# A change to a kernel

A Trainium2 kernel in Tile for eight cores. Each change is traced through the code before it is run; then its result is given, and at the end why.

## The inputs

From the reference program:

~~~python
kernel_name = 'mk_xattn_seq_d1_seqx_r4_30b351'
~~~

The reference program's inputs, by name, type and shape, before any split over the cores:

~~~text
x: bfloat16 [128, 128, 320]
ctx_2048: bfloat16 [128, 128, 512]
L0_xattn_to_q_w: bfloat16 [320, 320]
L0_xattn_to_k_w: bfloat16 [512, 320]
L0_xattn_to_v_w: bfloat16 [512, 320]
L0_xattn_to_k_object_w: bfloat16 [512, 320]
L0_xattn_to_v_object_w: bfloat16 [512, 320]
L0_xattn_to_k_others_w: bfloat16 [512, 320]
L0_xattn_to_v_others_w: bfloat16 [512, 320]
L0_xattn_to_k_ip_w: bfloat16 [512, 320]
L0_xattn_to_v_ip_w: bfloat16 [512, 320]
L0_xattn_to_out_w: bfloat16 [320, 320]
L0_xattn_to_out_b: bfloat16 [320]
~~~

## The kernel

This version passes the check below.

~~~python
from concourse import mybir, bass
from concourse.libnrt import get_dma_mask_from_physical, logical_to_physical_core_id, PhysicalAddress
from concourse.masks import make_identity
P = 128
BF = mybir.dt.bfloat16
F32 = mybir.dt.float32
AF = mybir.ActivationFunctionType
ALU = mybir.AluOpType
AX = mybir.AxisListType
NB, S, C, CA, H, D = 16, 128, 320, 512, 20, 16
SEGS = [(0, 77), (77, 81), (81, 85), (85, 128)]
PFX = "L0_xattn_to_"
WK = ["k_w", "k_object_w", "k_others_w", "k_ip_w"]
WV = ["v_w", "v_object_w", "v_others_w", "v_ip_w"]
NCHUNK = 8
PER = NB // NCHUNK
NLAND = 4
MANUAL = {mybir.EngineType.SP, mybir.EngineType.Pool, mybir.EngineType.PE, mybir.EngineType.Activation, mybir.EngineType.DVE}
def input_shard_spec():
    return {}
def kernel(tc, ins, outs):
    nc = tc.nc
    x, ctx = ins["x"], ins["ctx_2048"]
    out = outs[0]
    ov = out.rearrange("b q c -> q b c")
    w = {k[len(PFX):]: v for k, v in ins.items() if k.startswith(PFX)}
    NG = NB // 4
    with (
        tc.sbuf_pool(name="const", bufs=1) as const,
        tc.sbuf_pool(name="big", bufs=1) as big,
        tc.sbuf_pool(name="work", bufs=2) as work,
        tc.psum_pool(name="ps", bufs=2) as ps,
    ):
        wq = const.tile([P, 6, C], BF, name="wq")
        wkv = [const.tile([P, 4, 6 * P], BF, name=f"wkv{s}") for s in range(4)]
        wo = const.tile([P, 3, C], BF, name="wo")
        bias = const.tile([P, C], BF, name="bias")
        xTs = [big.tile([P, 5, 256], BF, name=f"xT{g}") for g in range(NG)]
        cTs = [big.tile([P, 4, 512], BF, name=f"cT{g}") for g in range(NG)]
        vaug = [big.tile([P, 4, 4, H, D + 1], BF, name=f"vaug{i}") for i in range(2)]
        st = [big.tile([P, 4, H, D + 1], BF, name=f"st{i}") for i in range(2)]
        mine = [big.tile([P, PER, C], BF, name=f"mine{j}") for j in range(NCHUNK)]
        land = [big.tile([P, 7, PER, C], BF, name=f"land{j}") for j in range(NLAND)]
        ident = const.tile([P, P], BF, name="ident")
        mk = const.tile([P, 4], F32, name="mk")
        me = const.tile([P, 1], F32, name="me")
        mo = const.tile([P, 1], F32, name="mo")
        spsum = ps.tile([P, 4, 512], F32, name="s", tag="s", bufs=1)
        pid = nc.sync.partition_id()
        def load_xT(g):
            src = x[bass.ds(pid * NB + 4 * g, 4)].rearrange("b (i t) c -> (b i) (t c)", t=2)
            nc.sync.dma_start_transpose(out=xTs[g][:], in_=src)
        def load_cT(g):
            nc.sync.dma_start_transpose(out=cTs[g][:], in_=ctx[bass.ds(pid * NB + 4 * g, 4)].rearrange("b s c -> (b s) c"))
        def load_xn(g):
            xn = work.tile([P, 4, C], BF, name="xn")
            nc.sync.dma_start(out=xn[:], in_=x[bass.ds(pid * NB + 4 * g, 4)].rearrange("b q c -> q b c"))
            return xn
        def load_k(eng, s):
            eng.dma_start(out=wkv[s][:, :, 0:C], in_=w[WK[s]].rearrange("(k p) c -> p k c", p=P))
        def load_v(eng, s):
            eng.dma_start(out=wkv[s][:, :, C:2 * C], in_=w[WV[s]].rearrange("(k p) c -> p k c", p=P))
        qw, ow = w["q_w"], w["out_w"]
        nc.scalar.dma_start(out=wq[:, 0:2, :], in_=qw[0:256].rearrange("(k p) c -> p k c", p=P))
        nc.scalar.dma_start(out=wq[0:64, 2, :], in_=qw[256:320])
        nc.scalar.dma_start(out=wq[64:128, 3, :], in_=qw[0:64])
        nc.scalar.dma_start(out=wq[:, 4:6, :], in_=qw[64:320].rearrange("(k p) c -> p k c", p=P))
        load_k(nc.scalar, 0)
        load_xT(0)
        load_cT(0)
        load_k(nc.scalar, 3)
        load_k(nc.scalar, 1)
        load_k(nc.scalar, 2)
        load_v(nc.scalar, 0)
        load_v(nc.sync, 3)
        load_v(nc.sync, 1)
        load_v(nc.sync, 2)
        nc.scalar.dma_start(out=wo[:, 0:2, :], in_=ow[0:256].rearrange("(k p) c -> p k c", p=P))
        nc.scalar.dma_start(out=wo[0:64, 2, :], in_=ow[256:320])
        nc.scalar.dma_start(out=wo[64:128, 2, :], in_=ow[256:320])
        nc.scalar.dma_start(out=bias[:], in_=w["out_b"][:].unsqueeze(0).to_broadcast([P, C]))
        for g in range(1, NG):
            load_xT(g)
            load_cT(g)
        nc.vector.memset(wq[64:128, 2, :], 0.0)
        nc.vector.memset(wq[0:64, 3, :], 0.0)
        nc.gpsimd.memset(mk[:], 1.0)
        nc.gpsimd.affine_select(out=mk[:], in_=mk[:], pattern=[[-32, 4]], compare_op=ALU.is_ge, fill=0.0, base=0, channel_multiplier=1)
        nc.gpsimd.affine_select(out=mk[:], in_=mk[:], pattern=[[32, 4]], compare_op=ALU.is_ge, fill=0.0, base=15, channel_multiplier=-1)
        nc.vector.tensor_reduce(out=me[:], in_=mk[:], axis=AX.X, op=ALU.add)
        nc.vector.tensor_scalar(mo[:], me[:], -1.0, 1.0, ALU.mult, ALU.add)
        make_identity(nc, ident[:])
        nc.vector.memset(vaug[0][:], 0.0)
        nc.vector.memset(st[0][:, :, :, D:D + 1], 1.0)
        nc.vector.memset(st[1][:, :, :, D:D + 1], 1.0)
        nc.gpsimd.memset(vaug[1][:], 0.0)
        for s in (0, 3, 1, 2):
            nc.gpsimd.tensor_copy(wkv[s][:, :, 704:768], wkv[s][:, :, 256:320])
        for s in (0, 3, 1, 2):
            nc.gpsimd.tensor_copy(wkv[s][:, :, 640:704], wkv[s][:, :, 320:384])
        def misc(shape, dt=F32):
            return ps.tile(shape, dt, name="m", tag="m")
        def proj(g, res):
            xT, cT = xTs[g], cTs[g]
            q = work.tile([P, 5, 256], BF, name="q")
            ke = work.tile([P, 5, 256], BF, name="ke")
            ko = work.tile([P, 5, 256], BF, name="ko")
            kr = work.tile([P, 3, 512], BF, name="kr")
            va, s1 = vaug[g % 2], st[g % 2]
            res[g] = (q, ke, ko, va)
            ks = {0: [(0, 0), (1, 1), (2, 2)], 1: [(3, 2), (4, 3), (5, 4)]}
            cv = cT[:].rearrange("p k (b s) -> p k b s", b=4)
            def kvproj(col, half=None):
                pk = misc([P, 4, 128])
                for s, (a, b) in enumerate(SEGS):
                    if half is None:
                        for k in range(4):
                            nc.tensor.matmul(pk[:, :, a:b], lhsT=wkv[s][:, k, col:col + 128], rhs=cv[:, k, :, a:b],
                                             start=k == 0, stop=k == 3)
                    else:
                        for z in range(2):
                            for k in range(4):
                                nc.tensor.matmul(pk[:, 2 * z:2 * z + 2, a:b], lhsT=wkv[s][:, k, half[z]:half[z] + 128],
                                                 rhs=cv[:, k, 2 * z:2 * z + 2, a:b], start=k == 0, stop=k == 3)
                return pk[:].rearrange("p b s -> p (b s)")
            for m in range(2):
                pq = misc([P, 512])
                for par in range(2):
                    for n, (kw, kx) in enumerate(ks[par]):
                        nc.tensor.matmul(pq[:, par * 256:par * 256 + 256], lhsT=wq[:, kw, m * 128:m * 128 + 128],
                                         rhs=xT[:, kx, :], start=n == 0, stop=n == 2)
                nc.vector.tensor_copy(q[:, 2 * m:2 * m + 2, :].rearrange("p z (b i t) -> p t (z b) i", b=2, t=2),
                                      pq[:].rearrange("p (t b i) -> p t b i", t=2, b=4))
                yield
            pq = misc([P, 256])
            for par in range(2):
                for n, (kw, kx) in enumerate(ks[par]):
                    for z in range(2):
                        nc.tensor.matmul(pq[64 * z:64 * z + 64, par * 128:par * 128 + 128], lhsT=wq[:, kw, 256:320],
                                         rhs=xT[:, kx, z * 128:z * 128 + 128], start=n == 0, stop=n == 2)
            nc.vector.tensor_copy(q[:, 4, :].rearrange("p (b i t) -> p t b i", b=2, t=2),
                                  pq[:].rearrange("p (t b i) -> p t b i", t=2, b=2))
            yield
            for m in range(2):
                pk = kvproj(128 * m)
                for dst, msk in ((ke, me), (ko, mo)):
                    nc.scalar.activation(dst[:, 2 * m:2 * m + 2, :].rearrange("p z f -> p (z f)"), pk, AF.Copy, scale=msk[:])
                yield
            pk = kvproj(256, (256, 640))
            nc.vector.tensor_scalar(ke[0:64, 4, :], pk[0:64, 0:256], me[0:64], None, ALU.mult)
            nc.scalar.activation(ko[0:64, 4, :], pk[0:64, 0:256], AF.Copy, scale=mo[0:64])
            nc.vector.tensor_scalar(ke[64:128, 4, :], pk[64:128, 256:512], me[64:128], None, ALU.mult)
            nc.scalar.activation(ko[64:128, 4, :], pk[64:128, 256:512], AF.Copy, scale=mo[64:128])
            nc.scalar.copy(kr[64:128, 0, 0:256], pk[64:128, 0:256])
            nc.scalar.copy(kr[0:64, 0, 256:512], pk[0:64, 256:512])
            yield
            for m in range(2):
                pk = kvproj(384 + 128 * m)
                nc.scalar.copy(kr[:, 1 + m], pk)
                yield
            for b in range(4):
                tv = misc([P, C], BF)
                rr = slice(64, 128) if b < 2 else slice(0, 64)
                nc.tensor.transpose(tv[:, 0:64], kr[rr, 0, b * 128:b * 128 + 128], ident[rr, rr])
                nc.tensor.transpose(tv[:, 64:192], kr[:, 1, b * 128:b * 128 + 128], ident[:])
                nc.tensor.transpose(tv[:, 192:320], kr[:, 2, b * 128:b * 128 + 128], ident[:])
                nc.vector.tensor_copy(s1[:, b, :, 0:D], tv[:].rearrange("p (h d) -> p h d", d=D))
                if b % 2:
                    if b == 3:
                        for s, (lo, hi) in enumerate(SEGS):
                            nc.sync.dma_start(out=va[lo:hi, :, s], in_=s1[lo:hi])
                    yield
        res, pts, xbs, ots, ons, tps = {}, {}, {}, {}, {}, {}
        def s_unit(i):
            p, u = divmod(i, 5)
            g, z = divmod(p, 2)
            q, ke, ko, va = res[g]
            sp = spsum[:, :, 256 * (i % 2):256 * (i % 2) + 256]
            for e, kk in enumerate((ke, ko)):
                for r in range(4):
                    rr = slice(32 * r, 32 * r + 32)
                    if u == 2:
                        row, c0 = 4, z * 128
                    else:
                        row, c0 = 2 * (u % 3 if u < 2 else u - 3) + (u > 2), z * 128
                    nc.tensor.matmul(sp[:, r, e * 128:e * 128 + 128], lhsT=kk[rr, row, c0:c0 + 128],
                                     rhs=q[rr, row, c0:c0 + 128], start=True, stop=True, tile_position=(32 * r, 0))
            pt = work.tile([P, 4, 256], BF, name="pt", bufs=6)
            nc.scalar.activation(pt[:], sp, AF.Exp, scale=0.25)
            pts[i] = pt
        def pv(p, n, gi):
            g, z = divmod(p, 2)
            b = z + 2 * n
            va = res[g][3]
            if gi == 0:
                ons[p, n] = (work.tile([P, 4, C], BF, name="on"), work.tile([P, 4 * H], F32, name="rl"))
            on, rl = ons[p, n]
            h0, nh = ((0, 7), (7, 7), (14, 6))[gi]
            o = ps.tile([P, 7, 4, D + 1], F32, name="o", tag="o")
            for j in range(nh):
                h = h0 + j
                if h < 16:
                    r, e = (h % 8) // 2, h % 2
                    pt = pts[5 * p + 3 * n + h // 8]
                else:
                    r, e = 2 * n + (h - 16) // 2, h % 2
                    pt = pts[5 * p + 2]
                nc.tensor.matmul(o[:, j], lhsT=pt[:, r, e * 128:e * 128 + 128], rhs=va[:, b, :, h, :], start=True, stop=True)
            rv = rl[:, 4 * h0:4 * (h0 + nh)].rearrange("p (h s) -> p h s", s=4)
            nc.vector.reciprocal(rv, o[:, 0:nh, :, D])
            nc.vector.tensor_tensor(on[:].rearrange("p s (h d) -> p h s d", d=D)[:, h0:h0 + nh],
                                    o[:, 0:nh, :, 0:D], rv.unsqueeze(3).to_broadcast([P, nh, 4, D]), ALU.mult)
            if gi == 2:
                t2 = work.tile([P, 2, C], BF, name="t2")
                nc.gpsimd.tensor_tensor(t2[:], on[:, 0:2], on[:, 2:4], ALU.add)
                os_ = work.tile([P, C], BF, name="os")
                nc.gpsimd.tensor_tensor(os_[:], t2[:, 0], t2[:, 1], ALU.add)
                ons[p, n] = os_
        def trans(p):
            tp = misc([P, 5, 128], BF)
            for n in range(2):
                os_ = ons[p, n]
                for m in range(2):
                    nc.tensor.transpose(tp[:, 2 * n + m], os_[:, m * 128:m * 128 + 128], ident[:])
                nc.tensor.transpose(tp[64 * n:64 * n + 64, 4], os_[:, 256:320], ident[:])
            ot = work.tile([P, 5, 128], BF, name="ot")
            nc.vector.tensor_copy(ot[:], tp[:])
            ots[p] = ot
        def oproj(p):
            g, z = divmod(p, 2)
            ot = ots[p]
            for n in range(2):
                po = misc([P, C])
                rr = slice(64 * n, 64 * n + 64)
                nc.tensor.matmul(po[:], lhsT=ot[:, 2 * n], rhs=wo[:, 0], start=True, stop=False)
                nc.tensor.matmul(po[:], lhsT=ot[:, 2 * n + 1], rhs=wo[:, 1], start=False, stop=False)
                nc.tensor.matmul(po[:], lhsT=ot[rr, 4], rhs=wo[rr, 2], start=False, stop=True)
                nc.vector.tensor_tensor(mine[p][:, n], po[:], xbs[g][1][:, z + 2 * n], ALU.add)
        def residual_load(g):
            xbs[g] = (load_xn(g), work.tile([P, 4, C], F32, name="xb"))
        def residual(g, z):
            xn, xb = xbs[g]
            nc.gpsimd.tensor_tensor(xb[:, z:z + 3:2], xn[:, z:z + 3:2], bias[:].unsqueeze(1).to_broadcast([P, 2, C]), ALU.add)
        def obatches(r, j):
            b0 = r * NB + 4 * (j // 2) + j % 2
            return ov[:, b0:b0 + 3:2, :]
        def oothers(j, n):
            return out.rearrange("(r b) q c -> q r b c", r=8)[:, 1:8, 4 * (j // 2) + j % 2 + 2 * n, :]
        def exchange(cc, j, first):
            l, sem = land[j % NLAND], cc.sems[j % NLAND]
            for arm in tc.SwitchCoreId([mybir.EngineType.Pool, mybir.EngineType.SP], n=256):
                r = arm.logical % 8
                if r == 0:
                    if first:
                        cc.wait_entry_barrier(synchronizes=[])
                    nc.sync.dma_start(out=obatches(0, j), in_=mine[j][:])
                    cc.wait_inc(sem, 80, acquire=[l[:]])
                    for n in range(2):
                        nc.sync.dma_start(out=oothers(j, n), in_=l[:, :, n])
                else:
                    ph = logical_to_physical_core_id(arm.logical - r, arm.pa.node_id, trn_type="TRN2")
                    pa = PhysicalAddress.from_phys(ph)
                    mask = get_dma_mask_from_physical(arm.pa.phys, ph)
                    cc.remote_dma(l[:, r - 1], mine[j][:], remote_sem=sem,
                                  pid=pa.pnc, routing_id=pa.rid, dma_engine_mask=mask)
        NP = 2 * NG
        todo = {}
        def at(i, f, *a):
            todo.setdefault(i, []).append((f, a))
        for p in range(NP):
            b = 5 * p
            for u in range(5):
                at(b + u, s_unit, b + u)
            for n, gi, k in ((0, 0, 2), (0, 1, 3), (0, 2, 4), (1, 0, 5), (1, 1, 6), (1, 2, 6)):
                at(b + k, pv, p, n, gi)
            at(b + 8, residual, p // 2, p % 2)
            at(b + 9, trans, p)
            at(b + 10, oproj, p)
        last = max(todo)
        for _ in proj(0, res):
            pass
        residual_load(0)
        def gather(cc, j, first):
            at(min(5 * j + 14, last), exchange, cc, j, first)
        feed = iter(())
        def run(lo, hi):
            nonlocal feed
            for i in range(lo, hi):
                if i % 10 == 0 and i // 10 + 1 < NG:
                    feed = proj(i // 10 + 1, res)
                    residual_load(i // 10 + 1)
                for f, a in todo.get(i, ()):
                    f(*a)
                next(feed, None)
        sched = tc.manual_schedule(engines=MANUAL)
        sched.__enter__()
        cut = 5 * 3 + 15
        run(0, 10)
        for g in range(NG):
            nc.gpsimd.tensor_copy(land[0][0:1, 0, 0, g:g + 1], xTs[g][0:1, 4, 0:1])
            nc.gpsimd.tensor_copy(land[0][0:1, 0, 1, g:g + 1], cTs[g][0:1, 3, 0:1])
        with tc.collective(replica_groups=[list(range(8))], shared_outs=[l[:] for l in land], sems=NLAND, alternate_barrier_sems=True) as cc:
            for j in range(NLAND):
                gather(cc, j, j == 0)
            run(10, cut)
        with tc.collective(replica_groups=[list(range(8))], shared_outs=[l[:] for l in land], sems=NLAND, alternate_barrier_sems=True) as cc:
            for j in range(NLAND, NCHUNK):
                gather(cc, j, j == NLAND)
            run(cut, last + 1)
        sched.__exit__(None, None, None)
~~~

## The check

Each version is built for the chip and then run in the instruction-level simulator with its race detector on. The run must end, and the outputs must be finite and agree with the reference within bounds. A version can fail by a data race, a semaphore race, a deadlock, NaN or inf, wrong values, a read of memory that it has not written, or a refusal by the build. The simulator fills memory that was never written with NaN and refuses most reads of bytes that still belong to an earlier tile. Tile gives a tile its slot at its first write; tiles of one tag take their slots in the order in which the code first writes them, while other ready work may be reordered; a deadlock over slots is found when the kernel is built.

## Change 1, to the kernel above

~~~diff
--- before.py
+++ after.py
@@ -15,6 +15,7 @@
 NCHUNK = 8
 PER = NB // NCHUNK
 NLAND = 4
+SEND, STORE = 12, 16
 MANUAL = {mybir.EngineType.SP, mybir.EngineType.Pool, mybir.EngineType.PE, mybir.EngineType.Activation, mybir.EngineType.DVE}
 def input_shard_spec():
     return {}
@@ -68,20 +69,16 @@
         load_k(nc.scalar, 0)
         load_xT(0)
         load_cT(0)
-        load_k(nc.scalar, 3)
-        load_k(nc.scalar, 1)
-        load_k(nc.scalar, 2)
-        load_v(nc.scalar, 0)
-        load_v(nc.sync, 3)
-        load_v(nc.sync, 1)
-        load_v(nc.sync, 2)
-        nc.scalar.dma_start(out=wo[:, 0:2, :], in_=ow[0:256].rearrange("(k p) c -> p k c", p=P))
-        nc.scalar.dma_start(out=wo[0:64, 2, :], in_=ow[256:320])
-        nc.scalar.dma_start(out=wo[64:128, 2, :], in_=ow[256:320])
-        nc.scalar.dma_start(out=bias[:], in_=w["out_b"][:].unsqueeze(0).to_broadcast([P, C]))
-        for g in range(1, NG):
-            load_xT(g)
-            load_cT(g)
+        for i in (3, 1, 2):
+            load_k(nc.sync, i)
+        for i in (0, 3, 1, 2):
+            load_v(nc.sync, i)
+        load_xT(1)
+        load_cT(1)
+        nc.sync.dma_start(out=wo[:, 0:2, :], in_=ow[0:256].rearrange("(k p) c -> p k c", p=P))
+        nc.sync.dma_start(out=wo[0:64, 2, :], in_=ow[256:320])
+        nc.sync.dma_start(out=wo[64:128, 2, :], in_=ow[256:320])
+        nc.sync.dma_start(out=bias[:], in_=w["out_b"][:].unsqueeze(0).to_broadcast([P, C]))
         nc.vector.memset(wq[64:128, 2, :], 0.0)
         nc.vector.memset(wq[0:64, 3, :], 0.0)
         nc.gpsimd.memset(mk[:], 1.0)
@@ -246,23 +243,27 @@
             return ov[:, b0:b0 + 3:2, :]
         def oothers(j, n):
             return out.rearrange("(r b) q c -> q r b c", r=8)[:, 1:8, 4 * (j // 2) + j % 2 + 2 * n, :]
-        def exchange(cc, j, first):
-            l, sem = land[j % NLAND], cc.sems[j % NLAND]
-            for arm in tc.SwitchCoreId([mybir.EngineType.Pool, mybir.EngineType.SP], n=256):
+        ENG = [mybir.EngineType.Pool, mybir.EngineType.SP]
+        def send(cc, j, first):
+            for arm in tc.SwitchCoreId(ENG, n=256):
                 r = arm.logical % 8
                 if r == 0:
                     if first:
                         cc.wait_entry_barrier(synchronizes=[])
                     nc.sync.dma_start(out=obatches(0, j), in_=mine[j][:])
-                    cc.wait_inc(sem, 80, acquire=[l[:]])
-                    for n in range(2):
-                        nc.sync.dma_start(out=oothers(j, n), in_=l[:, :, n])
                 else:
                     ph = logical_to_physical_core_id(arm.logical - r, arm.pa.node_id, trn_type="TRN2")
                     pa = PhysicalAddress.from_phys(ph)
                     mask = get_dma_mask_from_physical(arm.pa.phys, ph)
-                    cc.remote_dma(l[:, r - 1], mine[j][:], remote_sem=sem,
+                    cc.remote_dma(land[j % NLAND][:, r - 1], mine[j][:], remote_sem=cc.sems[j % NLAND],
                                   pid=pa.pnc, routing_id=pa.rid, dma_engine_mask=mask)
+        def store(cc, j):
+            l = land[j % NLAND]
+            for arm in tc.SwitchCoreId(ENG, n=256):
+                if arm.logical % 8 == 0:
+                    cc.wait_inc(cc.sems[j % NLAND], 80, acquire=[l[:]])
+                    for n in range(2):
+                        nc.sync.dma_start(out=oothers(j, n), in_=l[:, :, n])
         NP = 2 * NG
         todo = {}
         def at(i, f, *a):
@@ -277,24 +278,31 @@
             at(b + 9, trans, p)
             at(b + 10, oproj, p)
         last = max(todo)
+        sched = tc.manual_schedule(engines=MANUAL)
+        sched.__enter__()
         for _ in proj(0, res):
             pass
-        residual_load(0)
+        for g in range(2, NG):
+            load_xT(g)
+            load_cT(g)
+            residual_load(g - 2)
         def gather(cc, j, first):
-            at(min(5 * j + 14, last), exchange, cc, j, first)
+            at(min(5 * j + SEND, last), send, cc, j, first)
+            at(min(5 * j + STORE, last), store, cc, j)
         feed = iter(())
         def run(lo, hi):
             nonlocal feed
             for i in range(lo, hi):
                 if i % 10 == 0 and i // 10 + 1 < NG:
                     feed = proj(i // 10 + 1, res)
-                    residual_load(i // 10 + 1)
+                    if i:
+                        residual_load(i // 10 + 1)
+                n = {0: 4, 1: 3}.get(i % 10, 1) if i < 10 else 1
                 for f, a in todo.get(i, ()):
                     f(*a)
-                next(feed, None)
-        sched = tc.manual_schedule(engines=MANUAL)
-        sched.__enter__()
-        cut = 5 * 3 + 15
+                for _ in range(n):
+                    next(feed, None)
+        cut = 5 * (NLAND - 1) + STORE + 1
         run(0, 10)
         for g in range(NG):
             nc.gpsimd.tensor_copy(land[0][0:1, 0, 0, g:g + 1], xTs[g][0:1, 4, 0:1])
~~~

### Trace

1. The hunks in order.
   - New constants `SEND, STORE = 12, 16`.
   - Loads: `wkv`, `wo` and `bias` move to the SP queue. `load_xT(1)` and `load_cT(1)` come early, and groups 2 and 3 leave this place.
   - `exchange` splits into `send` (the entry barrier wait, rank 0's own store and the remote DMAs) and `store` (`wait_inc` 80 on `cc.sems[j % NLAND]`, reads of `land`, two stores).
   - `manual_schedule` now opens before `proj(0, res)`. Loads of groups 2 and 3 and `residual_load(0)`, `residual_load(1)` follow it (tags `xn`, `xb`).
   - `gather` puts `send` at 5j+12 and `store` at 5j+16.
   - `run` skips `residual_load` at i=0 and advances `feed` 4, 3, then 1 times. `cut` becomes 32.

2. Loads. `wkv[s][:, :, 0:C]` is still written for s=0 on the scalar queue and for 3, 1, 2 on SP, and V for all four on SP. `wo` keeps its three pieces, with both halves of row 2. `bias` is written before `residual` reads it at i=8. All DMA transposes still issue from SP, so no second transposing stream appears, which the Trainium skill's DMA page would call silent corruption. Groups 2 and 3 are traced before `run(0, 10)`, and so before `proj(2)` at i=10 and before the small Pool copies that read `xTs[g]` and `cTs[g]`. Every byte has a writer ahead of its reader.

3. `feed` pace. `proj` yields 2+1+2+1+2+2 = 10 times. For i=0..9 the calls are 4+3+8 = 15, so `proj(1)` is drained by i=5 and `next(feed, None)` absorbs the rest. Its q, ke, ko and kr tiles are the second of two buffers. Its `va` is `vaug[1]`, first read by `pv` of p=2 at i=12. For `proj(2)` at i=10 the q slot is that of q(0), last read by `s_unit(9)` at i=9. Its `va` DMA into `vaug[0]` is issued at i=19, after the last `pv` of p=1 at i=11. This part closes.

4. Does `send(j)` read `mine[j]` before it is written? `oproj(j)` stands at 5j+10 and `send(j)` at 5j+12. For j=7, 47 is clamped to last=45, where `oproj(7)` was appended earlier. At 45 the list is oproj(7), store(6), send(7), store(7): right order.

5. The cut. `store(3)` is at 31 and `cut` = 5*3+16+1 = 32, so the first collective holds i=10..31 and all four of its stores. `send(4)` is at 32, inside the second. Each collective uses each of its four semaphores once, with one wait of 80, the constant of the passing version; the seven senders and their masks are unchanged by the split. `land[0]` is refilled by j=4 only in the second collective, after `store(0)` at 16. The semaphore side holds.

6. Tag `xn`, two slots. The writers in order are xn(0) and xn(1) before the run, xn(2) at i=10 and xn(3) at i=20. The line is `nc.sync.dma_start(out=xn[:], ...)` on SP. xn(2) takes the slot of xn(0). The readers of xn(0) are `residual(0, 0)` at i=8 and `residual(0, 1)` at b+8 with p=1, which is i=13, both on `nc.gpsimd`. So the SP instruction at i=10 needs a Pool instruction traced at i=13.

7. Was this forward need harmless before? There, `exchange(0)` was at 14. Between 10 and 13 Pool had only its own arithmetic (`t2`, `os_`), and nothing tied Pool to SP. For xn(3), at i=20, the slot of xn(1) is freed by p=3, b+8 = 23; the old exchanges were at 19 and 24, both outside 20..23. The old positions therefore leave both windows free, and each engine's queue in its own order could still progress.

8. The new positions. `send(0)` is at 12, inside the window 10..13. `store(1)` is at 5+16 = 21 and `send(2)` at 10+12 = 22, both inside the window 20..23. Each is a `tc.SwitchCoreId(ENG, n=256)` with ENG holding both Pool and SP.

9. Does the switch close a cycle? Pool and SP are both in `MANUAL`, so each keeps traced order. SP order: xn(2) DMA (10), then the switch (12). Pool order: the switch (12), then `residual(0, 1)` (13). A runtime control block is scheduled as one discrete unit, with nothing from outside interleaved into it, so it can be placed only when SP and Pool have both reached it. SP reaches it only after the xn(2) DMA. That DMA is the tile's first write and needs the slot, which is released only after `residual(0, 1)`. Pool may place `residual(0, 1)` only after the switch. The chain runs xn(2) DMA → residual(0,1) → switch → xn(2) DMA.

10. Can another engine or slot break it? There are only two `xn` buffers, and xn(1) is held until i=23. The residual is fixed on Pool. `xb` is not the lock: xb(2) is first written at i=28, after the last read of xb(0) by `oproj(1)` at 15. If the switch were instead branched per engine with no joint placement, Pool could run its arm and go on to 13, and the cycle would open; the printed lines do not show how the builder joins the two.

11. Other places. `store` leaves arms empty for ranks 1 to 7, with no new operand. PSUM tags `o` and `s` keep their order. No unordered access to `land` or `mine` is found.

12. Weighing. Data, semaphore counts and vaug order hold. The one fault found is the slot cycle of step 9, the same on every core and schedule, repeated in window 20..23. It would appear when the kernel is built, before any wrong value could. The forecast is a deadlock over the `xn` slot, with the remaining doubt in how a two-engine switch is placed.

Verdict before the run: it deadlocks (chance of passing: 17 in 100).

### Result

The version deadlocked.

~~~text
concourse.bass_interp.DeadlockException: Deadlock detected!
Tile xn_768 (needed by I-769, InstDMACopy from kernel.py::58) is waiting for a slot of tag 'xn' (without tag= or offset=, a tile's tag is its name) of pool 'work' (bufs=2); all of that tag's slots are held by xn_362, xn_367.
Tile m_1304 (needed by I-1305, InstMatmult from kernel.py::120) is waiting for a slot of tag 'm' (without tag= or offset=, a tile's tag is its name) of pool 'ps' (bufs=2); all of that tag's slots are held by m_1272, m_1277.
If the tiles on a line above must be live at the same time, raise bufs= for their tag or give some of them another tag.
Core 0, ins I-878, BassTileSwitchBlock from kernel.py::248 deadlocked waiting for instruction I-769, InstDMACopy from kernel.py::58 to start in instruction I-878
Core 0, ins I-1181, InstTensorTensor from kernel.py::240 deadlocked waiting for instruction I-878, BassTileSwitchBlock from kernel.py::248 to start in instruction I-1181
Core 0, ins I-1250, InstTensorTensor from kernel.py::212 deadlocked waiting for instruction I-1181, InstTensorTensor from kernel.py::240 to start in instruction I-1250
Core 0, ins I-1252, InstTensorTensor from kernel.py::214 deadlocked waiting for instruction I-1250, InstTensorTensor from kernel.py::212 to complete in instruction I-1252
Core 0, ins I-1276, InstTensorTensor from kernel.py::235 deadlocked waiting for instruction I-1181, InstTensorTensor from kernel.py::240 to complete in instruction I-1276
Core 0, ins I-1281, InstTensorTensor from kernel.py::235 deadlocked waiting for instruction I-1181, InstTensorTensor from kernel.py::240 to complete in instruction I-1281
Core 0, ins I-1281, InstTensorTensor from kernel.py::235 deadlocked waiting for instruction I-1276, InstTensorTensor from kernel.py::235 to start in instruction I-1281
Core 0, ins I-1292, InstReciprocal from kernel.py::207 deadlocked waiting for instruction I-1281, InstTensorTensor from kernel.py::235 to start in instruction I-1292
[cut]
~~~

## Trying a fix

Steps 6 to 9 found this fault. xn_768, written by I-769, waits while xn_362 and xn_367 hold both slots; switch I-878 waits for I-769, and residual I-1181 for I-878. The oproj adds I-1276 and I-1281, and likely m_1304, only follow. A third slot frees both loads, at 10 and 20.

~~~diff
--- before.py
+++ after.py
@@ -55,5 +55,5 @@
             nc.sync.dma_start_transpose(out=cTs[g][:], in_=ctx[bass.ds(pid * NB + 4 * g, 4)].rearrange("b s c -> (b s) c"))
         def load_xn(g):
-            xn = work.tile([P, 4, C], BF, name="xn")
+            xn = work.tile([P, 4, C], BF, name="xn", bufs=3)
             nc.sync.dma_start(out=xn[:], in_=x[bass.ds(pid * NB + 4 * g, 4)].rearrange("b q c -> q b c"))
             return xn
~~~

xn(2) at 10 takes the empty third slot. xn(3) at 20 takes that of xn(0), last read at 13, so no SP load needs a later Pool instruction. The slot adds 2560 bytes per partition to about 193000, under the usable 208 KiB. xb keeps two slots: xb(2) is written at 28, after the last read of xb(0) at 15. The remaining risk is a fault hidden in the split of send and store. Chance of passing: 85 in 100.

The patched version passed the check.

The run confirms that a third `xn` slot cures the deadlock; it was not run on a chip. No order is added, and the whole change stays, with the loads at 10 and 20. The patch gives up 2560 bytes per partition. The same line serves the window 20 to 23, and no other place needs mending. The run shows that the tiles fit.

## Why change 1 failed

The deciding rule is that a switch over two engines is ordered as one block. Under the manual schedule, every instruction traced before it on either engine must therefore be able to start without any instruction that itself waits for the switch. The message confirms this for Pool and SP. Before the change, the exchanges at 14, 19 and 24 kept the switches clear of the windows 10 to 13 and 20 to 23.

On a chip. The build stops while the instructions are being ordered, so no program exists and nothing reaches a chip.

The trace in hindsight. Steps 6 to 9 decided it. The doubt in step 10, whether the switch is placed jointly on both engines, is settled by the message: the switch waits for the SP load, and the Pool residual waits for the switch. The failing build did not reach the second window, 20 to 23. In the patched version `store(1)` at 21 and `send(2)` at 22 stay inside it, but the load at 20 takes the slot of xn(0), last read at 13, so no load in that window waits for the slot of xn(1).

To carry over. When a switch over several engines is moved under a manual schedule, list every first write of a tile that is traced before it on one of those engines. If the slot it needs is freed only by an instruction that waits for the switch, directly or through other instructions, the two close a cycle, even if the line of the write did not change.
